# A change to a kernel

A Trainium2 kernel in raw Bass. Each change is traced through the code before it is run; then its result is given, and at the end why.

## The inputs

From the reference program:

~~~python
kernel_name = 'mk_xattn_ffn_d4_seqx_r8_e91ff7'
~~~

The reference program's inputs, by name, type and shape:

~~~text
x: float32 [128, 64, 128]
ctx_1024: float32 [128, 64, 128]
mask_Bx1xSxS2_if1: int32 [128, 1, 64, 64]
mask_Bx1x1xS2_bk0: bool [128, 1, 1, 64]
mask_Bx1xSxS2_ik1: int32 [128, 1, 64, 64]
mask_BxSxS2_ik1: int32 [128, 64, 64]
L0_xattn_W_q: float32 [128, 128]
L0_xattn_b_q: float32 [128]
L0_xattn_W_k: float32 [128, 128]
L0_xattn_b_k: float32 [128]
L0_xattn_W_v: float32 [128, 128]
L0_xattn_b_v: float32 [128]
L0_xattn_W_o: float32 [128, 128]
L0_xattn_b_o: float32 [128]
L0_ffn_gate_w: float32 [128, 8]
L0_ffn_gate_b: float32 [8]
L0_ffn_expert_w: float32 [8, 128, 128]
L0_ffn_expert_b: float32 [8, 128]
L1_xattn_Wq: float32 [128, 128]
L1_xattn_Wk: float32 [128, 128]
L1_xattn_Wv: float32 [128, 128]
L1_xattn_Wo: float32 [128, 128]
L1_xattn_rel_bias: float32 [16, 32]
L1_ffn_gate_w: float32 [2, 128]
L1_ffn_w1: float32 [2, 128, 512]
L1_ffn_b1: float32 [2, 512]
L1_ffn_w2: float32 [2, 512, 128]
L1_ffn_b2: float32 [2, 128]
L1_ffn_sw1: float32 [128, 512]
L1_ffn_sb1: float32 [512]
L1_ffn_sw2: float32 [512, 128]
L1_ffn_sb2: float32 [128]
L2_xattn_Wq: float32 [128, 128]
L2_xattn_bq: float32 [128]
L2_xattn_Wk: float32 [128, 128]
L2_xattn_bk: float32 [128]
L2_xattn_Wv: float32 [128, 128]
L2_xattn_bv: float32 [128]
L2_xattn_Wo: float32 [128, 128]
L2_xattn_bo: float32 [128]
L2_ffn_router_w: float32 [7, 128]
L2_ffn_routing_bias: float32 [7]
L2_ffn_sw1: float32 [352, 128]
L2_ffn_sw2: float32 [128, 352]
L2_ffn_sw3: float32 [352, 128]
L2_ffn_ew1: float32 [7, 352, 128]
L2_ffn_ew2: float32 [7, 128, 352]
L2_ffn_ew3: float32 [7, 352, 128]
L3_xattn_gamma: float32 [128]
L3_xattn_beta: float32 [128]
L3_ffn_Wq: float32 [4, 128, 128]
L3_ffn_bq: float32 [4, 128]
L3_ffn_Wk: float32 [4, 128, 128]
L3_ffn_bk: float32 [4, 128]
L3_ffn_Wv: float32 [4, 128, 128]
L3_ffn_bv: float32 [4, 128]
L3_ffn_Wg1: float32 [128, 128]
L3_ffn_bg1: float32 [128]
L3_ffn_Wg2: float32 [128, 4]
L3_ffn_bg2: float32 [4]
L3_ffn_Wo: float32 [128, 128]
L3_ffn_bo: float32 [128]
~~~

## The kernel

This version passes the check below. Parts that the changes do not touch are left out, as marked.

~~~python
from contextlib import ExitStack
import itertools
import math
import numpy as np
import concourse.bass as bass
from concourse import mybir
ALU = mybir.AluOpType
ACT = mybir.ActivationFunctionType
AX = mybir.AxisListType
F32 = mybir.dt.float32
F32R = mybir.dt.float32r
BF16 = mybir.dt.bfloat16
I32 = mybir.dt.int32
U8 = mybir.dt.uint8
P = 128
S = 64
B2 = 2
H = 16
DH = P // H
# ... lines 20 to 25 stand in the diff
        if last is not None:
            n = min(n, last)
        if n <= 0:
            return
    eng.wait_ge(sem, n)
def run_steps(eng, count, depth, ring, step):
    for i in range(count + depth):
# ... lines 33 to 43 left out
def allocate(c, nc, ctx, NT):
    c.nc, c.NT = nc, NT
    c.sb = lambda name, shape, dt=F32: ctx.enter_context(nc.sbuf_tensor(name, shape, dt))
# ... lines 47 to 51 left out
    c.ident = c.sb("ident", [P, P])
    c.ident_bf = c.sb("ident_bf", [P, P], BF16)
    c.head_of_row = c.sb("head_of_row", [P, 4])
    c.batch_of_row = c.sb("batch_of_row", [P, P], BF16)
def load_x(c, x_dram, parts, sems, rel=None, first=None):
    NT = c.NT
# ... lines 58 to 60 left out
    with ExitStack() as ctx:
# ... lines 62 to 90 left out
        def _(pool):
            run = chain(pool, made)
            run(pool.memset(c.ident[:, :], 0.0))
            run(pool.affine_select(out=c.ident[:, :], in_=c.ident[:, :], compare_op=ALU.not_equal, fill=1.0,
                                   base=0, pattern=[[-1, P]], channel_multiplier=1))
            run(pool.tensor_copy(c.ident_bf[:, :], c.ident[:, :]))
# ... lines 97 to 136 left out
def spread_relative(sp, rel, spread):
    for b in range(B2):
        sp.dma_start(rel["bias"][S * b:S * b + S, :, :],
                     bass.AP(rel["scratch"].tensor, 0, [[1, S], [2 * S, H], [1, S]])).then_inc(spread, 16)
def split_relative(pool, rel, spread, made):
    bias, high, parts = rel["bias"], rel["high"], rel["parts"]
    pool.wait_ge(spread, 16 * B2)
    pool.tensor_copy(parts[0:S, :, :], bias[0:S, :, :]).then_inc(made, 1)
    pool.tensor_copy(high[S:P, :, :], bias[S:P, :, :]).then_inc(made, 1)
    pool.wait_ge(made, 2)
    pool.tensor_tensor(parts[S:P, :, :], bias[S:P, :, :], high[S:P, :, :], ALU.subtract).then_inc(made, 1)
    pool.wait_ge(made, 3)
class Scales:
    def __init__(self, c, name, sems, den=None, times=None, tiles=None):
        self.tiles = slice(0, tiles or c.NT)
# ... lines 152 to 185 left out
    def scalar(self, act):
        c = self.c
        if self.times is not None:
            dst, src, factor = self.times
            act.activation(dst, src, ACT.Copy, scale=factor).then_inc(self.times_made, 1)
# ... lines 191 to 208 left out
def attention(c, name, sems, w, mask=None, key_mask=False, rel=None, scale=1.0, ctxT=None, q_bias=None, k_bias=None,
              v_bias_col=None, out_bias=None, moe=None, out=None, late=(), times=None, ready=None, gates=None,
              split=None):
    nc, NT = c.nc, c.NT
    DEPTH = 8
    masked = mask is not None
    with ExitStack() as ctx:
        sb = lambda n, shape, dt=F32: ctx.enter_context(nc.sbuf_tensor(f"{name}_{n}", shape, dt))
        pb = lambda n, shape: ctx.enter_context(nc.psum_tensor(f"{name}_{n}", shape, F32))
        sem = lambda n: sems(f"{name}_{n}")
        xhat = sb("xhat", [P, RING, P])
        xT = sb("xT", [P, RING, P])
# ... lines 221 to 224 left out
        ctx_sb = None if moe else sb("ctxT", [P, RING, P])
# ... lines 226 to 230 left out
        less = sb("less_max", [P, 2, H, S])
        PT = sb("probs_T", [P, 2, 8, P])
# ... lines 233 to 237 left out
            M_raw = sb("mask_raw", [P, RING, MC, S], U8 if key_mask else I32)
            Mb = sb("mask_bias", [P, RING, MC, S], BF16)
        psS = pb("S", [P, 4, 512])
# ... lines 241 to 243 left out
        psO = pb("O", [P, 512])
        ON, Y = 256, 256
        ctx_loaded = [] if moe else [sem(f"ctx_loaded{r}") for r in range(RING)]
        mask_loaded = [sem(f"mask_loaded{r}") for r in range(RING)] if masked else []
        xhat_made, xT_done, xT_kept = sem("xhat_made"), sem("xT_done"), sem("xT_kept")
        qk_done, qk_kept, v_done, v_kept = sem("qk_done"), sem("qk_kept"), sem("v_done"), sem("v_kept")
        wide_made, mask_made, s_done = sem("wide_made"), sem("mask_made"), sem("s_done")
        max_made, less_made = sem("max_made"), sem("less_made")
        pt0_done, pt1_done, pt0_kept, pt1_kept = sem("pt0_done"), sem("pt1_done"), sem("pt0_kept"), sem("pt1_kept")
        o_done, rden_made, on_made = sem("o_done"), sem("rden_made"), sem("on_made")
# ... lines 254 to 258 left out
        if split:
            W = split[0].shape[1]
# ... lines 261 to 279 left out
        def _(sp):
            def step(i, r):
# ... lines 282 to 290 left out
                for u, s in at(i, r, 0):
                    if not moe:
                        wait(sp, v_done, u - 3)
                        sp.dma_start(ctx_sb[:, s, :], ctxT[:, bass.ds(u * P, P)]).then_inc(ctx_loaded[s], 16)
                    if masked:
                        wait(sp, mask_made, u - 3)
                        for g in range(4):
                            if key_mask:
                                sp.dma_start(M_raw[32 * g:32 * g + B2, s, 0, :], mask[bass.ds(u * B2, B2), :]
                                             ).then_inc(mask_loaded[s], 16)
                            else:
                                sp.dma_start(M_raw[32 * g:32 * g + 32, s, :, :],
                                             mask[bass.ds(u * P, P), :].rearrange("(c i) k -> i c k", c=4)
                                             ).then_inc(mask_loaded[s], 16)
# ... lines 305 to 323 left out
        def _(pool):
# ... lines 325 to 331 left out
            def step(i, r):
                if masked:
                    for u, s in at(i, r, 2):
                        wait(pool, mask_loaded[s], turns(u, s, 64))
                        wait(pool, s_done, u - 3)
# ... lines 337 to 339 left out
                for u, s in at(i, r, 3):
                    wait(pool, qk_kept, u + 1)
                    wait(pool, s_done, u - 3)
# ... lines 343 to 368 left out
        def _(pe):
            def transposed(u, s, half):
                for gj in range(4):
                    h = 8 * half + 2 * gj
                    mm = pe.transpose(psPT[:, P * gj:P * gj + P],
                                      less[:, s % 2, h:h + 2, :].rearrange("p h k -> p (h k)"), c.ident[:, :])
                return mm
            def step(i, r):
# ... lines 377 to 379 left out
                for u, s in at(i, r, 4):
# ... lines 381 to 385 left out
                    for b in range(B2):
                        for h in range(2):
# ... lines 388 to 390 left out
                            mm = pe.matmul(o.rearrange("p (g d) -> p g d", d=DH), src[:, b * S:b * S + S],
                                           wv.rearrange("k (g h d) -> k g h d", g=8, h=2)[:, :, h, :],
                                           start=b == 0, stop=True, skip_group_check=True)
                    mm.then_inc(v_done, 1)
                for u, s in at(i, r, 4):
# ... lines 396 to 416 left out
                    for g in range(4):
                        for b in range(B2):
                            mm = pe.matmul(psS[S * b:S * b + S, g, 0:256],
# ... lines 420 to 422 left out
                    mm.then_inc(s_done, 1)
                for u, s in at(i, r, 1):
# ... lines 425 to 427 left out
                    pe.transpose(psTY[:, 0:P], xhat[:, s, :], c.ident[:, :]).then_inc(xT_done, 1)
                for u, s in at(i, r, 7):
                    wait(pe, on_made, u + 1)
                    pe.transpose(psO[:, ON:ON + P], On[:, s, :], c.ident[:, :]).then_inc(oT_done, 1)
# ... lines 432 to 435 left out
                for u, s in at(i, r, 2):
# ... lines 437 to 441 left out
                    if moe:
                        wait(pe, wc_made, u + 1)
                        for o in (0, P):
                            for b in range(B2):
                                mm = pe.matmul(psQKV[:, o + S * b:o + S * b + S], Wc[:, s, b, o:o + P],
                                               xT[:, s, S * b:S * b + S], start=o == 0 and b == 0, stop=True,
                                               skip_group_check=True)
                    else:
                        pe.matmul(psQKV[:, 0:P], w["q"][:, 0, :], xT[:, s, :], start=True, stop=True,
                                  skip_group_check=True)
                        mm = pe.matmul(psQKV[:, P:2 * P], w["k"][:, 0, :], ctx_sb[:, s, :], start=False, stop=True,
                                       skip_group_check=True)
                    mm.then_inc(qk_done, 1)
                for u, s in at(i, r, 6):
# ... lines 456 to 458 left out
                    for gj in range(8):
                        for q in (0, 2, 1, 3):
                            rows = slice(32 * q, 32 * q + 32)
                            mm = pe.matmul(psO[rows, 18 * gj:18 * gj + 18], PT[:, s % 2, gj, rows],
# ... lines 463 to 465 left out
                    mm.then_inc(o_done, 1)
                for u, s in at(i, r, 7):
# ... lines 468 to 470 left out
                    pe.matmul(psTY[:, Y:Y + P], oT[:, s, :], w["o"][:, :], start=True, stop=True,
                              skip_group_check=True).then_inc(y_done, 1)
# ... lines 473 to 477 left out
        def _(act):
            if scales:
                scales.scalar(act)
            def step(i, r):
# ... lines 482 to 486 left out
                for u, s in at(i, r, 4):
# ... lines 488 to 490 left out
                    wait(act, o_done, u - 3)
# ... lines 492 to 501 left out
                for u, s in at(i, r, 7):
# ... lines 503 to 512 left out
                    else:
                        act.activation(oT[:, s, :], psO[:, ON:ON + P], ACT.Copy).then_inc(oT_kept, 1)
                if not moe:
                    for u, s in at(i, r, 1):
                        wait(act, xT_done, u + 1)
                        wait(act, qk_done, u - 3)
                        act.activation(xT[:, s, :], psTY[:, 0:P], ACT.Copy).then_inc(xT_kept, 1)
                for u, s in at(i, r, 5):
                    wait(act, o_done, u - 1)
# ... lines 522 to 524 left out
                for u, s in at(i, r, 2):
                    wait(act, qk_done, u + 1)
                    wait(act, s_done, u - 3)
                    wait(act, wide_made, u - 3)
                    qd, kd = still, flat
                    if moe:
                        for b in range(B2):
                            cols = slice(S * b, S * b + S)
                            act.activation(qd[:, s, cols], psQKV[:, cols], ACT.Identity, scale=scale,
                                           bias=moe["q_bias"][:, bass.ds(B2 * u + b, 1)])
                            last = act.activation(kd[:, s, cols], psQKV[:, P + S * b:P + S * b + S], ACT.Identity,
                                                  bias=moe["k_bias"][:, bass.ds(B2 * u + b, 1)])
                        last.then_inc(qk_kept, 1)
                    elif q_bias is not None:
                        scales.ready(act, u, True)
                        act.activation(qd[:, s, :], psQKV[:, 0:P], ACT.Identity, scale=scale, bias=q_bias)
                        act.activation(kd[:, s, :], psQKV[:, P:2 * P], ACT.Identity, bias=k_bias).then_inc(qk_kept, 1)
                    else:
                        act.activation(qd[:, s, :], psQKV[:, 0:P], ACT.Copy)
                        act.activation(kd[:, s, :], psQKV[:, P:2 * P], ACT.Copy).then_inc(qk_kept, 1)
# ... lines 545 to 645 left out
def linear_attention(c, name, sems, w, mask, scale, ctxT, q_bias, k_bias, v_bias, out_bias, times):
    nc, NT = c.nc, c.NT
    DEPTH = 8
    FILL = 1e-9
    with ExitStack() as ctx:
        sb = lambda n, shape, dt=F32: ctx.enter_context(nc.sbuf_tensor(f"{name}_{n}", shape, dt))
        pb = lambda n, shape: ctx.enter_context(nc.psum_tensor(f"{name}_{n}", shape, F32))
        sem = lambda n: sems(f"{name}_{n}")
        xhat, xT = sb("xhat", [P, RING, P]), sb("xT", [P, RING, P])
        ctx_sb = sb("ctxT", [P, RING, P])
# ... lines 656 to 658 left out
        M_raw = sb("mask_raw", [P, RING, S], I32)
        W = sb("weights", [P, RING, H, S])
        X, mark = sb("X", [P, 2, P]), sb("mark", [P, 1])
        psS, psX = pb("S", [P, 4, 512]), pb("psX", [P, B2, 512])
        psTQK, psVY = pb("TQK", [P, 512]), pb("VY", [P, 512])
        Q, K, Y = P, 2 * P, P
        ctx_loaded = [sem(f"ctx_loaded{r}") for r in range(RING)]
        mask_loaded = [sem(f"mask_loaded{r}") for r in range(RING)]
        cleared, xhat_made, xT_done, xT_kept = sem("cleared"), sem("xhat_made"), sem("xT_done"), sem("xT_kept")
        v_done, v_kept, qk_done, qk_kept = sem("v_done"), sem("v_kept"), sem("qk_done"), sem("qk_kept")
        wide_made, s_done = sem("wide_made"), sem("s_done")
# ... lines 670 to 707 left out
        def _(pe):
            def step(i, r):
# ... lines 710 to 714 left out
                for u, s in at(i, r, 4):
                    wait(pe, wide_made, u + 1)
                    for g in range(4):
                        for b in range(B2):
                            mm = pe.matmul(psS[S * b:S * b + S, g, 0:256],
# ... lines 720 to 732 left out
                for u, s in at(i, r, 2):
                    wait(pe, v_kept, u)
                    wait(pe, ctx_loaded[s], turns(u, s))
                    pe.matmul(psVY[:, 0:P], ctx_sb[:, s, :], w["v"][:, 0, :], start=True, stop=True,
                              skip_group_check=True).then_inc(v_done, 1)
                for u, s in at(i, r, 6):
# ... lines 739 to 741 left out
                    pe.matmul(psVY[:, Y:Y + P], X[:, s % 2, :], w["o"][:, :], start=True, stop=True,
                              skip_group_check=True).then_inc(y_done, 1)
                for u, s in at(i, r, 2):
                    wait(pe, xT_kept, u + 2, NT)
                    pe.matmul(psTQK[:, K:K + P], w["k"][:, 0, :], ctx_sb[:, s, :], start=True, stop=True,
                              skip_group_check=True)
                    pe.matmul(psTQK[:, Q:Q + P], w["q"][:, 0, :], xT[:, s, :], start=False, stop=True,
                              skip_group_check=True).then_inc(qk_done, 1)
                for u, s in at(i, r, 5):
                    if u >= NT - 3:
                        wait(pe, v_kept, u + 1)
                    for j in range(4):
                        for g in range(4):
                            for b in range(B2):
                                mm = pe.matmul(psX[32 * g:32 * g + 32, b, 0:S],
# ... lines 757 to 853 left out
class Front:
    def __init__(self, c, name, ctx, sems, extra=0):
        nc = c.nc
        self.c = c
        self.xhat = ctx.enter_context(nc.sbuf_tensor(name + "_xhat", [P, 2, GT, P + extra], F32))
        self.xh = ctx.enter_context(nc.sbuf_tensor(name + "_xh", [P, 2, N4], F32R))
        self.xl = ctx.enter_context(nc.sbuf_tensor(name + "_xl", [P, 2, N4], F32R))
        self.psT = ctx.enter_context(nc.psum_tensor(name + "_psT", [P, N4], F32))
# ... lines 862 to 902 left out
        mm = pe.matmul(psR[WIDE * j:WIDE * j + WIDE, 0:P], wide[:, :], xT[:, P * j:P * j + P], start=True, stop=True,
                       skip_group_check=True, tile_position=(0, WIDE * j))
    return mm
def gate_logits(c, name, sems, gate, bias, E, r):
    nc, NT, NG = c.nc, c.NT, c.NT // GT
    with ExitStack() as ctx:
        xT = ctx.enter_context(nc.sbuf_tensor(name + "_xT", [P, 2, N4], F32))
# ... lines 910 to 993 left out
def chosen_gates(c, name, sems, k, gate, bias, expert_w, expert_b, rel, E=8, THRESHOLD=0.1):
    nc, NT, NG = c.nc, c.NT, c.NT // GT
    CT = P // E
    CG, NC = CT // GT, NT // CT
    STEPS = NG + 8
    with ExitStack() as ctx:
        sb = lambda n, shape, dt=F32: ctx.enter_context(nc.sbuf_tensor(f"{name}_{n}", shape, dt))
        sem = lambda n: sems(f"{name}_{n}")
        staged = sb("staged", [P, E, P])
        xhat, xT, red = sb("xhat", [P, 2, GT, P]), sb("xT", [P, 2, N4]), sb("red", [P, 2, CT])
        psT = ctx.enter_context(nc.psum_tensor(name + "_psT", [P, 2, N4], F32))
        psL = ctx.enter_context(nc.psum_tensor(name + "_psL", [P, NC, N4], F32))
        psR = ctx.enter_context(nc.psum_tensor(name + "_psR", [P, N4], F32))
        wide, rowsT = sb("gate_wide", [P, WIDE]), sb("rows_T", [P, 2, P])
        widened, r_done, r_kept = sem("widened"), sem("r_done"), sem("r_kept")
        psW = ctx.enter_context(nc.psum_tensor(name + "_psW", [P, N4], F32))
# ... lines 1010 to 1087 left out
        def _(dve):
            scales.vector(dve)
            run = chain(dve, gates)
            for i in range(STEPS):
# ... lines 1092 to 1108 left out
                for q in chunk(i, CG + 3):
                    L, R = logits(q), red[:, q % 2, :]
# ... lines 1111 to 1118 left out
                for q in chunk(i, CG + 5):
                    L, R = logits(q), red[:, q % 2, :]
# ... lines 1121 to 1124 left out
                for q in chunk(i, CG + 6):
                    L, R = logits(q), red[:, q % 2, :]
# ... lines 1127 to 1134 left out
def soft_moe(c, name, sems, k, later, E=8, HALF=4):
    nc, NT = c.nc, c.NT
    NP, CT = NT // 2, P // E
    with ExitStack() as ctx:
        sem = lambda n: sems(f"{name}_{n}")
        psA = ctx.enter_context(nc.psum_tensor(name + "_psA", [P, 2, HALF, P], F32))
        psD = ctx.enter_context(nc.psum_tensor(name + "_psD", [P, 4, HALF, P], F32))
        psB = ctx.enter_context(nc.psum_tensor(name + "_psB", [P, 2, GT, P], F32))
        parts = ctx.enter_context(nc.sbuf_tensor(name + "_parts", [P, 4, HALF, P], F32))
# ... lines 1144 to 1229 left out
def routed_relu(c, name, sems, gd, w1, b1, w2, out_bias, sorted_x=None, HC=4):
    nc, NT, NG = c.nc, c.NT, c.NT // GT
    UNITS = 3 * HC
    with ExitStack() as ctx:
        f = Front(c, name, ctx, sems)
        sb = lambda n, shape, dt=F32: ctx.enter_context(nc.sbuf_tensor(f"{name}_{n}", shape, dt))
        pb = lambda n, shape: ctx.enter_context(nc.psum_tensor(f"{name}_{n}", shape, F32))
        sem = lambda n: sems(f"{name}_{n}")
# ... lines 1238 to 1241 left out
        psD, psH, psY, psO = pb("D", [P, N4]), pb("H", [P, 2, N4]), pb("Y", [P, 2, N4]), pb("O", [P, N4])
# ... lines 1243 to 1245 left out
        used, y_done, y_kept, o_done = sem("used"), sem("y_done"), sem("y_kept"), sem("o_done")
# ... lines 1247 to 1251 left out
        at = steps_of(NG)
# ... lines 1253 to 1260 left out
        def _(pe):
            def second(u, s, q):
# ... lines 1263 to 1265 left out
                mm = products(pe, psY[:, s, :], w2[0][:, q, :], w2[1][:, q, :], hh[:, q % 3, :], hl[:, q % 3, :],
                              first=q == 0, last=q == UNITS - 1)
                mm.then_inc(used, 1)
            def step(i, r):
                for q in range(UNITS):
# ... lines 1271 to 1283 left out
                    for u, s in at(i, r, 2):
                        if q < 3:
                            second(u, s, q + UNITS - 3)
                        if q == 4:
                            wait(pe, y_kept, u + 1)
                            wait(pe, summed, u * GT)
                            for k in range(GT):
                                mm = pe.transpose(psO[:, P * k:P * k + P], ysb[:, s, P * k:P * k + P],
                                                  c.ident[:, :])
                            mm.then_inc(o_done, 1)
# ... lines 1294 to 1302 left out
        def _(act):
            def step(i, r):
                for q in range(UNITS):
# ... lines 1306 to 1312 left out
                    for u, s in at(i, r, 2):
                        if q == 2:
                            wait(act, used, u * UNITS + UNITS)
                            wait(act, o_done, u - 1)
                            act.activation(ysb[:, s, :], psY[:, s, :], ACT.Identity, bias=out_bias).then_inc(y_kept, 1)
                    for u, s in at(i, r, 0):
                        if q == 0:
                            wait(act, f.xT_done, u - 1)
                        for k in ((0,), (1, 2), (), (3,))[q] if q < 4 else ():
                            t = u * GT + k
                            last = act.activation(f.xhat[:, s, k, :], c.x[:, t, :], ACT.Identity,
                                                  bias=c.nmr[:, bass.ds(t, 1)], scale=c.rstd[:, bass.ds(t, 1)])
# ... lines 1325 to 1352 left out
        def _(dve):
            def step(i, r):
                for q in range(UNITS):
# ... lines 1356 to 1364 left out
                    for u, s in at(i, r, 2):
                        if q == 7:
                            wait(dve, o_done, u + 1)
# ... lines 1368 to 1395 left out
def clear_sorted(sp, sorted_x, zero, spare, cleared, PARTS=4):
# ... lines 1397 to 1403 left out
def route_tokens(c, name, sems, r, E):
    nc, NT = c.nc, c.NT
    NR = r.groups
    MOST = -(-NT * P // N4)
    with ExitStack() as ctx:
        sb = lambda n, shape, dt=F32: ctx.enter_context(nc.sbuf_tensor(f"{name}_{n}", shape, dt))
        sem = lambda n: sems(f"{name}_{n}")
# ... lines 1411 to 1414 left out
        before, one = sb("before", [P, P], BF16), sb("one", [P, P], BF16)
# ... lines 1416 to 1419 left out
        psW = ctx.enter_context(nc.psum_tensor(name + "_psW", [P, NT * E], F32))
# ... lines 1421 to 1425 left out
        L = c.logits[:, :, 0:E]
# ... lines 1427 to 1458 left out
        def _(dve):
# ... lines 1460 to 1470 left out
            dve.tensor_copy(r.own[:, :], psI[:, 0:1]).then_inc(own_kept, 1)
# ... lines 1472 to 1506 left out
def swiglu(c, name, sems, r, IP, E):
    nc, NT = c.nc, c.NT
# ... lines 1509 to 1512 left out
    with ExitStack() as ctx:
        f = Front(c, name, ctx, sems, 1)
        sb = lambda n, shape, dt=F32: ctx.enter_context(nc.sbuf_tensor(f"{name}_{n}", shape, dt))
        pb = lambda n, shape: ctx.enter_context(nc.psum_tensor(f"{name}_{n}", shape, F32))
        sem = lambda n: sems(f"{name}_{n}")
# ... lines 1518 to 1522 left out
        psA, psG, psY, psO = pb("A", [P, 2, N4]), pb("G", [P, 2, N4]), pb("Y", [P, 2, N4]), pb("O", [P, N4])
        a_done, a_kept, h_made = sem("a_done"), sem("a_kept"), sem("h_made")
        hh_made, hl_made, used = sem("hh_made"), sem("hl_made"), sem("used")
        y_kept, o_done, o_kept = sem("y_kept"), sem("o_done"), sem("o_kept")
# ... lines 1527 to 1532 left out
        at = steps_of(NG)
# ... lines 1534 to 1567 left out
        def _(pool):
# ... lines 1569 to 1576 left out
            def step(i, r_):
                for q in range(IC):
# ... lines 1579 to 1588 left out
                    if q == 1:
                        for g, u, s in own_at(i, r_, 2):
# ... lines 1591 to 1593 left out
                            pool.tensor_copy(token[:, g % TR, :], f.xhat[:, s, :, P].bitcast(I32)
# ... lines 1595 to 1607 left out
        def _(pe):
            def step(i, r_):
                for q in range(IC):
                    for u, s in at(i, r_, 2):
# ... lines 1612 to 1619 left out
                        for ps, o in ((psA, 0), (psG, IP)):
                            cols = slice(o + q * P, o + q * P + P)
                            mm = products(pe, ps[:, z, :], wu_h[:, cols], wu_l[:, cols], f.xh[:, s, :], f.xl[:, s, :])
                        mm.then_inc(a_done, 1)
                    for u, s in at(i, r_, 3):
# ... lines 1625 to 1628 left out
                        cols = slice(2 * IP + q * P, 2 * IP + q * P + P)
                        products(pe, psY[:, s, :], wu_h[:, cols], wu_l[:, cols], hh[:, q, :], hl[:, q, :],
                                 first=q == 0, last=q == IC - 1).then_inc(used, 1)
                    if q == 1:
                        for u, s in at(i, r_, 1):
# ... lines 1634 to 1636 left out
                            for k in range(GT):
                                src = f.xhat[:, s, k, 0:P] if routed(u) else r.xhat[:, u * GT + k, 0:P]
                                mm = pe.transpose(f.psT[:, P * k:P * k + P], src, c.ident[:, :])
                            mm.then_inc(f.xT_done, 1)
                        for u, s in at(i, r_, 4):
                            wait(pe, y_kept, u + 1)
                            wait(pe, o_kept, u)
                            for k in range(GT):
                                mm = pe.transpose(psO[:, P * k:P * k + P], yT[:, s, P * k:P * k + P], c.ident[:, :])
                            mm.then_inc(o_done, 1)
            run_all(pe, step)
        @block.scalar
        def _(act):
            def step(i, r_):
                for q in range(IC):
# ... lines 1652 to 1656 left out
                    for u, s, p in before(i, r_, q):
# ... lines 1658 to 1660 left out
                        act.activation(hh[:, p, :], h[:, p, :], ACT.Copy).then_inc(hh_made, 1)
                    if q == 0:
                        for u, s in at(i, r_, 4):
                            wait(act, used, u * IC + IC)
                            wait(act, o_done, u - 1)
                            act.activation(yT[:, s, :], psY[:, s, :], ACT.Copy).then_inc(y_kept, 1)
# ... lines 1667 to 1672 left out
        def _(dve):
            def step(i, r_):
# ... lines 1675 to 1689 left out
                for g, u, s in own_at(i, r_, 4):
                    wait(dve, o_done, u + 1)
                    wait(dve, y_stored[s], (g - s) * 8 * GT)
                    dve.tensor_copy(y_out[:, s].rearrange("p t d -> p (t d)"), psO[:, :]).then_inc(o_kept, 1)
                for u, s in shared_at(i, r_, 4):
                    wait(dve, o_done, u + 1)
                    for k in range(GT):
                        t = u * GT + k
                        last = dve.scalar_tensor_tensor(out=c.x[:, t, :], in0=psO[:, P * k:P * k + P],
# ... lines 1699 to 1704 left out
class RootScales:
# ... lines 1706 to 1738 left out
    def seed(self, dve, n):
        self.behind(dve, n, 3)
        dve.tensor_scalar(self.root.bitcast(I32), self.var.bitcast(I32), -0.5, float(0x5F3759DF), ALU.mult, ALU.add
# ... lines 1742 to 1758 left out
def gather_attention(c, name, sems, r, ctx_dram, ctxT, mask, gamma, beta, scale):
    nc, NT = c.nc, c.NT
    GR, GO = 8, 16
    LAST = 20
    with ExitStack() as octx:
        o_all = octx.enter_context(nc.sbuf_tensor(name + "_o_all", [P, NT, P + 1], F32))
        with ExitStack() as ctx:
            sb = lambda n, shape, dt=F32: ctx.enter_context(nc.sbuf_tensor(f"{name}_{n}", shape, dt))
# ... lines 1767 to 1776 stand in the diff
            new_tmp = sb("new_tmp", [P, 5, GO])
            psX, psS, psP, psO = (pb("X", [P, 2, 512]), pb("S", [P, 2, 512]), pb("P", [P, 2, 512]),
# ... lines 1779 to 1785 stand in the diff
            mb_made, s_done, max_made = sem("mb_made"), sem("s_done"), sem("max_made")
            p_made, pT_done, pT_kept, o_done = sem("p_made"), sem("pT_done"), sem("pT_kept"), sem("o_done")
            o_kept, o_stats, o_scales = sem("o_kept"), sem("o_stats"), sem("o_scales")
            x_based, o_normed, o_normed_dve, o_scaled = (sem("x_based"), sem("o_normed"), sem("o_normed_dve"),
                                                         sem("o_scaled"))
            x_new, x_new_stats, new_scales = sem("x_new"), sem("x_new_stats"), sem("new_scales")
            groups = lambda v, size: lambda u: v[:, u:u + size]
            of_x = RootScales(name + "_x", sems, lambda u: xs, tmp, groups(c.rstd, GR), groups(c.nmr, GR), scales_made,
# ... lines 1794 to 1802 left out
            def group_at(i, lag, size=GR):
# ... lines 1804 to 1808 left out
            def turns(u):
                return (u // RING + 1) * 16
            @block.sync
            def _(sp):
                for i in range(-2 * GR, NT + LAST):
                    for u, n in group_at(i, -2 * GR):
                        sp.dma_start(r.xhat[:, u:u + GR, 0:P],
# ... lines 1816 to 1822 stand in the diff
                        wait(sp, s_done, u - 3)
# ... lines 1824 to 1834 stand in the diff
                        x4 = c.x[:, u:u + GT, :]
                        pool.tensor_tensor(x4, x4, beta.unsqueeze(1).broadcast_to([P, GT, P]), ALU.add
                                           ).then_inc(x_based, 1)
                    for u, n in four_at(i, 43):
                        pool.wait_ge(o_normed, (n + 1) * (GT - 1))
                        pool.wait_ge(o_normed_dve, n + 1)
                        x4, o4 = c.x[:, u:u + GT, :], o_all[:, u:u + GT, 0:P]
                        pool.tensor_tensor(o4, o4, gamma.unsqueeze(1).broadcast_to([P, GT, P]), ALU.mult
                                           ).then_inc(o_scaled, 1)
                        pool.wait_ge(o_scaled, n + 1)
                        pool.wait_ge(x_based, n + 1)
                        pool.tensor_tensor(x4, x4, o4, ALU.add).then_inc(x_new, 1)
# ... lines 1847 to 1880 stand in the diff
                        pe.transpose(psX[:, u % 2, 0:P], xhat[:, s, :], c.ident[:, :]).then_inc(xT_done, 1)
            @block.scalar
            def _(act):
                for i in range(NT + 40):
# ... lines 1885 to 1891 stand in the diff
                        wait(act, s_done, u - 3)
                        act.activation(xT[:, s, :], psX[:, u % 2, 0:P], ACT.Copy).then_inc(xT_kept, 1)
# ... lines 1894 to 1900 stand in the diff
                    for u, s in at(i, 11):
                        wait(act, scales_made, u // GR + 1)
                        wait(act, xT_done, u - 3)
                        act.activation(xhat[:, s, :], c.x[:, u, :], ACT.Identity, bias=c.nmr[:, u:u + 1],
                                       scale=c.rstd[:, u:u + 1]).then_inc(xhat_made, 1)
                    for u, s in at(i, 39):
                        if u % GT == GT - 1:
                            continue
                        wait(act, o_scales, u // GO + 1)
                        act.activation(o_all[:, u, 0:P], o_all[:, u, 0:P], ACT.Identity, bias=o_nmr[:, u:u + 1],
                                       scale=o_rstd[:, u:u + 1]).then_inc(o_normed, 1)
            @block.vector
            def _(dve):
                for i in range(NT + 47):
                    for u, n in group_at(i, 8):
                        wait(dve, x_stats, u + GR)
# ... lines 1917 to 1923 left out
                    for which, lag, size in ((of_x, 9, GR), (of_o, 37, GO), (of_new, 61, GO)):
                        for u, n in group_at(i, lag, size):
                            which.squared(dve, n, 0)
                    for which, lag, size in ((of_x, 10, GR), (of_o, 38, GO), (of_new, 62, GO)):
                        for u, n in group_at(i, lag, size):
                            which.refined(dve, u, n, 1)
                    for u, s in at(i, 0):
                        if u % GR == 0:
                            dve.wait_ge(y_loaded[u // GR], 16)
# ... lines 1933 to 1935 left out
                    for which, lag, size in ((of_x, 8, GR), (of_o, 36, GO), (of_new, 60, GO)):
                        for u, n in group_at(i, lag, size):
                            which.between(dve, n)
                    for which, lag, size in ((of_x, 9, GR), (of_o, 37, GO), (of_new, 61, GO)):
                        for u, n in group_at(i, lag, size):
                            which.scaled(dve, n, 0)
                    for which, lag, size in ((of_x, 10, GR), (of_o, 38, GO), (of_new, 62, GO)):
# ... lines 1943 to 1947 left out
                    for which, lag, size in ((of_x, 8, GR), (of_o, 36, GO), (of_new, 60, GO)):
                        for u, n in group_at(i, lag, size):
                            which.total(dve, n)
                    for which, lag, size in ((of_x, 9, GR), (of_o, 37, GO), (of_new, 61, GO)):
                        for u, n in group_at(i, lag, size):
                            which.refined(dve, u, n, 0)
                    for which, lag, size in ((of_x, 10, GR), (of_o, 38, GO), (of_new, 62, GO)):
                        for u, n in group_at(i, lag, size):
                            which.scaled(dve, n, 2)
                    for u, s in at(i, 0):
                        wait(dve, x_summed, u + 1)
                        dve.bn_stats(xs[:, u % GR, :], c.x[:, u, :]).then_inc(x_stats, 1)
                    for which, lag, size in ((of_x, 8, GR), (of_o, 36, GO), (of_new, 60, GO)):
                        for u, n in group_at(i, lag, size):
                            which.variance(dve, n)
                    for which, lag, size in ((of_x, 9, GR), (of_o, 37, GO), (of_new, 61, GO)):
                        for u, n in group_at(i, lag, size):
                            which.squared(dve, n, 1)
                    for which, lag, size in ((of_x, 10, GR), (of_o, 38, GO), (of_new, 62, GO)):
                        for u, n in group_at(i, lag, size):
                            which.refined(dve, u, n, 2)
# ... lines 1969 to 1975 stand in the diff
                            which.seed(dve, n)
                    for which, lag, size in ((of_x, 9, GR), (of_o, 37, GO), (of_new, 61, GO)):
                        for u, n in group_at(i, lag, size):
                            which.scaled(dve, n, 1)
                    for which, lag, size in ((of_x, 10, GR), (of_o, 38, GO), (of_new, 62, GO)):
                        for u, n in group_at(i, lag, size):
# ... lines 1982 to 1989 stand in the diff
                        wait(dve, o_scales, u // GO + 1)
                        dve.tensor_scalar(o_all[:, u, 0:P], o_all[:, u, 0:P], o_rstd[:, u:u + 1], o_nmr[:, u:u + 1],
                                          ALU.mult, ALU.add).then_inc(o_normed_dve, 1)
                    for u, s in at(i, 44):
                        wait(dve, x_new, u // GT + 1)
                        dve.bn_stats(c.stats[:, u, :], c.x[:, u, :]).then_inc(x_new_stats, 1)
                dve.wait_ge(new_scales, NT // GO)
def gate_constants(pool, moe, made, E):
# ... lines 1998 to 2000 left out
    for b in range(B2):
        for half in range(B2):
            run(pool.memset(moe["mean_of"][S * half:S * half + S, b:b + 1], 1.0 / S if half == b else 0.0))
# ... lines 2004 to 2007 left out
def mixture_gates(c, name, sems, wg1, bg1, wg2, bg2, bias_w, moe, scale, E=4, TOP_K=2):
    nc, NT = c.nc, c.NT
    NB = B2 * NT
    with ExitStack() as ctx:
        sb = lambda n, shape, dt=F32: ctx.enter_context(nc.sbuf_tensor(f"{name}_{n}", shape, dt))
        pb = lambda n, shape: ctx.enter_context(nc.psum_tensor(f"{name}_{n}", shape, F32))
        sem = lambda n: sems(f"{name}_{n}")
        mean_of, every, mean_rstd, earlier, place = (moe[n] for n in ("mean_of", "every", "mean_rstd", "earlier",
                                                                       "place"))
# ... lines 2017 to 2021 left out
        at, last, first = sb("at", [NB, E]), sb("last", [NB, 1]), sb("first", [NB, 1])
        two, part = sb("two", [NB, 2]), sb("part", [NB, E])
        psP, psH, psL, psW, psB = (pb("P", [P, 512]), pb("Hd", [P, 512]), pb("L", [P, 512]), pb("W", [P, 512]),
# ... lines 2025 to 2034 left out
        def _(dve):
# ... lines 2036 to 2045 left out
            run(dve.tensor_reduce(red[:, :], lg[:, :], AX.X, ALU.max))
# ... lines 2047 to 2049 left out
            run(dve.tensor_tensor(tie[:, :, :], other, mine, ALU.is_equal))
            run(dve.tensor_tensor(tie[:, :, :], tie[:, :, :], earlier[:, :, :], ALU.mult))
            run(dve.tensor_tensor(pair[:, :, :], pair[:, :, :], tie[:, :, :], ALU.add))
            run(dve.tensor_reduce(rank[:, :], pair[:, :, :], AX.X, ALU.add))
# ... lines 2054 to 2056 left out
            run(dve.tensor_reduce(last[:, :], at[:, :], AX.X, ALU.max))
            run(dve.tensor_reduce(first[:, :], at[:, :], AX.X, ALU.add))
# ... lines 2059 to 2062 left out
            run(dve.tensor_reduce(red[:, :], w[:, :], AX.X, ALU.add))
# ... lines 2064 to 2066 left out
            for j, where in enumerate((first, last)):
                run(dve.scalar_tensor_tensor(out=part[:, :], in0=place[:, :], scalar=where[:, 0:1], in1=w[:, :],
                                             op0=ALU.is_equal, op1=ALU.mult))
                run(dve.tensor_reduce(two[:, j:j + 1], part[:, :], AX.X, ALU.add))
            dve.tensor_copy(two[:, :], two[:, :]).then_inc(two_made, 1)
            dve.wait_ge(at_spread, 1)
            run(dve.tensor_copy(moe["at"][:, :, :].rearrange("p j b -> p (j b)"), psA[:, 0:2 * NB]))
            dve.wait_ge(two_spread, 1)
            run(dve.tensor_copy(moe["two"][:, :, :].rearrange("p j b -> p (j b)"), psP[:, 0:2 * NB]))
# ... lines 2076 to 2082 left out
        def _(pe):
            pe.wait_ge(spread_made, 1)
            pe.matmul(psP[:, 0:P], mean_nmr[:, :, :, :].rearrange("p q k b -> p (q k b)"), every[:, :], start=True,
                      stop=False, skip_group_check=True)
            pe.wait_ge(spread_made, 2)
            for t in range(NT):
                q = t % 4
                mm = pe.matmul(psP[32 * q:32 * q + 32, 0:P], mean_rstd[:, 32 * t:32 * t + 32], c.x[:, t, :],
                               start=False, stop=t >= NT - 4, skip_group_check=True, tile_position=(0, 32 * q))
            mm.then_inc(pooled_done, 1)
            pe.wait_ge(rows_kept, 1)
            pe.transpose(psW[:, 0:P], rows[:, :], c.ident[:, :]).then_inc(turned, 1)
# ... lines 2095 to 2099 left out
            for j, where in enumerate((first, last)):
                mm = pe.matmul(psA[:, j * NB:(j + 1) * NB], where[:, 0:1].broadcast_to([NB, P]), c.ident[0:NB, 0:NB],
                               start=True, stop=True, skip_group_check=True)
            mm.then_inc(at_spread, 1)
            pe.wait_ge(two_made, 1)
            for j in range(2):
                mm = pe.matmul(psP[:, j * NB:(j + 1) * NB], two[:, j:j + 1].broadcast_to([NB, P]),
                               c.ident[0:NB, 0:NB], start=True, stop=True, skip_group_check=True)
            mm.then_inc(two_spread, 1)
            pe.wait_ge(w_made, 1)
            pe.transpose(psW[0:E, 0:NB], w[:, :], c.ident[0:NB, 0:NB]).then_inc(pe_done, 1)
            pe.wait_ge(wT_made, 1)
            for j in range(3):
                mm = pe.matmul(psB[:, j * P:j * P + NB], bias_w[:, j, :], wT[:, :], start=j == 0, stop=True,
                               skip_group_check=True)
            mm.then_inc(pe_done, 1)
        @block.scalar
        def _(act):
            act.wait_ge(pooled_done, 1)
            act.activation(rows[:, :], psP[:, 0:P], ACT.Copy).then_inc(rows_kept, 1)
            act.wait_ge(turned, 1)
            act.activation(pooled[:, :].rearrange("p (k q b) -> p q k b", q=4, b=B2),
                           psW[:, 0:P].rearrange("p (q k b) -> p q k b", q=4, b=B2), ACT.Copy).then_inc(act_done, 1)
            act.wait_ge(pe_done, 1)
            act.activation(hidden[:, :], psH[:, 0:NB], ACT.Relu, bias=bg1).then_inc(act_done, 1)
            act.wait_ge(exp_in, 1)
            act.activation(lg[:, :], lg[:, :], ACT.Exp).then_inc(act_done, 1)
def store_x(c, out, sems):
    NT = c.NT
# ... lines 2129 to 2142 left out
def program(nc, a, out, NT, stages):
    with ExitStack() as outer:
# ... lines 2145 to 2159 left out
            def sb(n, shape, dt=F32):
                return ctx.enter_context(nc.sbuf_tensor(f"{name}_w_{n}", shape, dt))
# ... lines 2162 to 2174 left out
            def sb(n, shape, dt=F32):
                return c.sb(f"{name}_w_{n}", shape, dt)
# ... lines 2177 to 2195 left out
                   "bias": sb("rel_bias", [P, H, S]), "high": sb("rel_high", [P, H, S], F32R),
# ... lines 2197 to 2249 left out
            moe = {"two": sb("two", [P, 2, B2 * NT]), "at": sb("at", [P, 2, B2 * NT], I32),
                   "q_bias": sb("q_bias", [P, P]), "k_bias": sb("k_bias", [P, P]),
                   "v_bias": sb("v_bias", [P, P]),
                   "mean_of": sb("mean_of", [P, B2]), "every": sb("every", [P, P]),
                   "mean_rstd": sb("mean_rstd", [P, NT // 4 * (P + B2)]),
                   "earlier": sb("earlier", [B2 * NT, E, E]), "place": sb("place", [B2 * NT, E])}
# ... lines 2256 to 2259 left out
        if "L0a" in stages:
            w, bq, bk, bv, bo, bqs = L0a_set
            attention(c, "L0a", sems, w, mask=a["mask0"], scale=SC, ctxT=a["ctx_T"],
# ... lines 2263 to 2278 left out
        if "L1a" in stages:
# ... lines 2280 to 2291 left out
            attention(c, "L1a", sems, w, mask=a["mask1"], key_mask=True, rel=rel, ctxT=a["ctx_T"],
# ... lines 2293 to 2388 left out
    I = inp["L2_ffn_sw1"].shape[0]
# ... lines 2390 to 2410 left out
~~~

## The check

Each version is built for the chip and then run in the instruction-level simulator with its race detector on. The run must end, and the outputs must be finite and agree with the reference within bounds. A version can fail by a data race, a semaphore race, a deadlock, NaN or inf, wrong values, a read of memory that it has not written, or a refusal by the build. The simulator fills memory that was never written with NaN and refuses most reads of bytes that still belong to an earlier tile.

## Change 1, to the kernel above

~~~diff
--- before.py
+++ after.py
@@ -20,6 +20,7 @@
 RING = 4
 EPS = 1e-5
 MASKED = -(2.0 ** 100)
+APART = -(2.0 ** 120)
 IN_RANGE = "at most four places of 384 columns, added up from products of 0 or 1 with 0, 384, 768 and 1152"
 def wait(eng, sem, n, last=None):
     if isinstance(n, int):
@@ -1767,10 +1768,10 @@
             pb = lambda n, shape: ctx.enter_context(nc.psum_tensor(f"{name}_{n}", shape, F32))
             sem = lambda n: sems(f"{name}_{n}")
             xhat, xT = sb("xhat", [P, RING, P]), sb("xT", [P, RING, P])
-            kT, v = sb("ctxT", [P, RING, P]), sb("ctx", [S, RING, B2, P + 1])
-            m_raw, mb = sb("mask_raw", [P, GR, S], I32), sb("mask_bias", [P, NT, S], BF16)
+            kT, v = sb("ctxT", [P, RING, P]), sb("ctx", [P, RING, P + 1])
+            m_raw, mb = sb("mask_raw", [P, GR, S], I32), sb("mask_bias", [P, 2, GR, P], BF16)
             less = sb("less_max", [P, RING])
-            pr, prT = sb("probs", [P, RING, S]), sb("probs_T", [S, RING, P])
+            pr, prT = sb("probs", [P, RING, P]), sb("probs_T", [P, RING, P])
             xs, tmp = sb("x_stats", [P, GR, 6]), sb("x_tmp", [P, 5, GR])
             os, o_tmp = sb("o_stats", [P, GO, 6]), sb("o_tmp", [P, 5, GO])
             o_rstd, o_nmr = sb("o_rstd", [P, NT]), sb("o_nmr", [P, NT])
@@ -1779,7 +1780,7 @@
                                   pb("O", [P, 2, 512]))
             k_loaded = [sem(f"ctxT_loaded{q}") for q in range(RING)]
             v_loaded = [sem(f"ctx_loaded{q}") for q in range(RING)]
-            m_loaded, ones_made = sem("mask_loaded"), sem("ones_made")
+            m_loaded, ones_made, apart_made = sem("mask_loaded"), sem("ones_made"), sem("apart_made")
             y_loaded = [sem(f"y_loaded{q}") for q in range(NT // GR)]
             x_summed, x_stats, scales_made = sem("x_summed"), sem("x_stats"), sem("scales_made")
             xhat_made, xT_done, xT_kept = sem("xhat_made"), sem("xT_done"), sem("xT_kept")
@@ -1816,7 +1817,7 @@
                                      r.token_y[u * P:(u + GR) * P, :].rearrange("(t p) d -> p t d", p=P)
                                      ).then_inc(y_loaded[n], 16)
                     for u, n in group_at(i, 2):
-                        wait(sp, mb_made, n)
+                        wait(sp, mb_made, 2 * n)
                         sp.dma_start(m_raw[:, :, :], mask[u * P:(u + GR) * P, :].rearrange("(t p) k -> p t k", p=P)
                                      ).then_inc(m_loaded, 16)
                     for u, s in at(i, 8):
@@ -1824,11 +1825,13 @@
                         sp.dma_start(kT[:, s, :], ctxT[:, u * P:(u + 1) * P]).then_inc(k_loaded[s], 16)
                     for u, s in at(i, 12):
                         wait(sp, o_done, u - 3)
-                        sp.dma_start(v[:, s, :, 0:P], ctx_dram[u * P:(u + 1) * P, :].rearrange("(b t) d -> t b d", b=B2)
-                                     ).then_inc(v_loaded[s], 16)
+                        sp.dma_start(v[:, s, 0:P], ctx_dram[u * P:(u + 1) * P, :]).then_inc(v_loaded[s], 16)
             @block.gpsimd
             def _(pool):
-                pool.memset(v[:, :, :, P:P + 1], 1.0).then_inc(ones_made, 1)
+                for b in range(B2):
+                    pool.memset(mb[S * b:S * b + S, :, :, S * (1 - b):S * (1 - b) + S], APART).then_inc(apart_made, 1)
+                pool.wait_ge(apart_made, B2)
+                pool.memset(v[:, :, P:P + 1], 1.0).then_inc(ones_made, 1)
                 for i in range(NT + 44):
                     for u, n in four_at(i, 16):
                         pool.wait_ge(xhat_made, u + GT)
@@ -1847,34 +1850,27 @@
             @block.tensor
             def _(pe):
                 pe.wait_ge(ones_made, 1)
+                pe.wait_ge(apart_made, B2)
                 for i in range(NT + LAST):
                     for u, s in at(i, 16):
                         wait(pe, p_made, u + 1)
                         wait(pe, pT_kept, u - 1)
-                        pe.transpose(psP[0:S, u % 2, 0:P], pr[:, s, :], c.ident[:, :]).then_inc(pT_done, 1)
+                        pe.transpose(psP[:, u % 2, 0:P], pr[:, s, :], c.ident[:, :]).then_inc(pT_done, 1)
                     for u, s in at(i, 14):
-                        wait(pe, mb_made, u // GR + 1)
+                        wait(pe, mb_made, 2 * (u // GR + 1))
                         wait(pe, p_made, u - 1)
                         wait(pe, k_loaded[s], turns(u))
                         wait(pe, xT_kept, u + 1)
-                        for b in range(B2):
-                            half = slice(S * b, S * b + S)
-                            pe.matmul(psS[half, u % 2, 0:S], c.ident_bf[:, half], mb[:, u, :],
-                                      start=True, stop=False, skip_group_check=True)
-                        for b in range(B2):
-                            half = slice(S * b, S * b + S)
-                            mm = pe.matmul(psS[half, u % 2, 0:S], xT[:, s, half], kT[:, s, half],
-                                           start=False, stop=True, skip_group_check=True)
-                        mm.then_inc(s_done, 1)
+                        pe.matmul(psS[:, u % 2, 0:P], c.ident_bf[:, :], mb[:, u // GR % 2, u % GR, :],
+                                  start=True, stop=False, skip_group_check=True)
+                        pe.matmul(psS[:, u % 2, 0:P], xT[:, s, :], kT[:, s, :],
+                                  start=False, stop=True, skip_group_check=True).then_inc(s_done, 1)
                     for u, s in at(i, 18):
                         wait(pe, pT_kept, u + 1)
                         wait(pe, v_loaded[s], turns(u))
                         wait(pe, o_kept, u - 1)
-                        for b in range(B2):
-                            half = slice(S * b, S * b + S)
-                            mm = pe.matmul(psO[half, u % 2, 0:P + 1], prT[:, s, half], v[:, s, b, :],
-                                           start=True, stop=True, skip_group_check=True)
-                        mm.then_inc(o_done, 1)
+                        pe.matmul(psO[:, u % 2, 0:P + 1], prT[:, s, :], v[:, s, :],
+                                  start=True, stop=True, skip_group_check=True).then_inc(o_done, 1)
                     for u, s in at(i, 12):
                         wait(pe, xhat_made, u + 1)
                         wait(pe, xT_kept, u - 1)
@@ -1885,7 +1881,7 @@
                     for u, s in at(i, 15):
                         wait(act, max_made, u + 1)
                         wait(act, pT_done, u - 3)
-                        act.activation(pr[:, s, :], psS[:, u % 2, 0:S], ACT.Exp, bias=less[:, s:s + 1]
+                        act.activation(pr[:, s, :], psS[:, u % 2, 0:P], ACT.Exp, bias=less[:, s:s + 1]
                                        ).then_inc(p_made, 1)
                     for u, s in at(i, 13):
                         wait(act, xT_done, u + 1)
@@ -1894,7 +1890,7 @@
                     for u, s in at(i, 17):
                         wait(act, pT_done, u + 1)
                         wait(act, o_done, u - 3)
-                        act.activation(prT[:, s, :], psP[0:S, u % 2, 0:P], ACT.Copy).then_inc(pT_kept, 1)
+                        act.activation(prT[:, s, :], psP[:, u % 2, 0:P], ACT.Copy).then_inc(pT_kept, 1)
                     for u, s in at(i, 19):
                         wait(act, o_done, u + 1)
                         act.activation(o_all[:, u, :], psO[:, u % 2, 0:P + 1], ACT.Copy).then_inc(o_kept, 1)
@@ -1969,7 +1965,7 @@
                     for u, s in at(i, 14):
                         wait(dve, s_done, u + 1)
                         wait(dve, p_made, u - 3)
-                        dve.tensor_reduce(less[:, s:s + 1], psS[:, u % 2, 0:S], AX.X, ALU.max, negate=True
+                        dve.tensor_reduce(less[:, s:s + 1], psS[:, u % 2, 0:P], AX.X, ALU.max, negate=True
                                           ).then_inc(max_made, 1)
                     for which, lag, size in ((of_x, 8, GR), (of_o, 36, GO), (of_new, 60, GO)):
                         for u, n in group_at(i, lag, size):
@@ -1982,8 +1978,11 @@
                             which.shift(dve, u, n)
                     for u, n in group_at(i, 11):
                         wait(dve, m_loaded, 16 * (n + 1))
-                        dve.tensor_scalar(mb[:, u:u + GR, :], m_raw[:, :, :], 0.0, MASKED, ALU.is_equal, ALU.mult
-                                          ).then_inc(mb_made, 1)
+                        wait(dve, s_done, u - GR)
+                        for b in range(B2):
+                            own = slice(S * b, S * b + S)
+                            dve.tensor_scalar(mb[own, n % 2, :, own], m_raw[own, :, :], 0.0, MASKED, ALU.is_equal,
+                                              ALU.mult).then_inc(mb_made, 1)
                     for u, s in at(i, 39):
                         if u % GT < GT - 1:
                             continue
~~~

### Trace

1. Hunks in order.
- Constant `APART = -(2.0 ** 120)` is added.
- `v` becomes [P, RING, P+1]; `mb` becomes [P, 2, GR, P] BF16, two slots; `pr` and `prT` become [P, RING, P].
- Semaphore `apart_made` is added.
- SP: the `m_raw` load waits `mb_made` 2n instead of n.
- SP: `v[:, s, 0:P]` is loaded without rearrange. Pool: two memsets of `mb`, a wait on `apart_made`, the ones column of `v`.
- PE: waits `apart_made` B2; full transpose into `psP`; one mask matmul and one score matmul into `psS[:, u % 2, 0:P]`; one matmul into `psO`; `mb_made` wait becomes 2*(u//GR+1).
- ACT: Exp over 0:P.
- ACT: copy of `psP` over all partitions.
- DVE: max over 0:P.
- DVE: new `wait(dve, s_done, u - GR)`, two `tensor_scalar` per group into `mb[own, n % 2, :, own]`.

2. Space. `v` per partition falls from 4*2*129*4 = 4128 to 2064 bytes. `mb` is now 2*8*128*2 = 4096 bytes, against NT*128 before. `pr` grows from 1024 to 2048. `prT` keeps 2048. The only growth, 1024 bytes in `pr`, is small. Every PSUM output stays in one bank: at most 129 fp32 columns of 512.

3. Counts of `mb_made`. Each group now increments twice, so groups 0..n give 2(n+1). PE for tile u needs group u//GR: u=0..7 waits 2, u=8 waits 4, u=16 waits 6, the last group waits 2*NT/GR, which is the total. SP reloading `m_raw` for group n needs both reads of group n-1: 2n, with n=0 returning early in `wait`, n=1 waiting 2, n=2 waiting 4. All increments come from DVE, whose queue the Trainium skill (PSUM — Partial Sum Buffer) calls strict FIFO, and each target is a full even count. The counts agree.

4. Reuse of an `mb` slot. Can group n overwrite slot n%2 while PE reads group n-2? With u = 8n, group n-2 covers tiles u-16..u-9, done when `s_done` reaches u-8 = u-GR. n=0: -8, skipped; n=1: 0, skipped, slot 1 is unread; n=2: waits 8, tiles 0..7 done. `s_done` rides on the second matmul, and the same page states that matmuls complete in program order, so the mask matmul is covered. The new wait closes this.

5. Deadlock from that wait? The bodies of `group_at` and `at` are left out; the lag is read as i = u + lag. DVE at i = 8n+11 waits for tile 8n-9. At i = 8n+10 DVE already ran `wait(dve, s_done, u + 1)` for tile 8n-4, a larger count. For n=2, 8 is needed and 13 was already seen. The wait adds no new edge. SP at i = 8n+2 waits for DVE's step 8(n-1)+11, the same pairing as before. No cycle appears.

6. Who writes `mb` before PE reads it? Pool writes `mb[0:64, :, :, 64:128]` and `mb[64:128, :, :, 0:64]` in both slots. DVE writes `mb[0:64, n%2, :, 0:64]` and `mb[64:128, n%2, :, 64:128]`. Together they cover every element of a slot. PE waits `apart_made` 2 before its loop and `mb_made` per tile. All bytes read are written and ordered.

7. Pool memsets against DVE writes of `mb`: no printed wait on `apart_made` stands on DVE. Do the bytes overlap? Partitions 0..63: row t of slot q starts at byte (q*8+t)*256; DVE writes bytes 0..127 of the row, pool bytes 128..255. Partitions 64..127: the reverse. The element sets are disjoint, though interleaved along the free axis, so no byte is written by both. An indirect order may also exist: DVE at i=0 waits `y_loaded`, which does not pass through pool. For group 0 the case rests on disjointness alone. How finely the race detector resolves strided patterns is not printed, and the Trainium skill does not say.

8. Neighbours on pool. The two memsets touch different partitions; the third touches `v` and follows `pool.wait_ge(apart_made, B2)`. Both waits on `apart_made` ask for the full count 2, so no partial set of increments meets them. The ones column `v[:, :, P:P + 1]` is disjoint from the DMA target `v[:, s, 0:P]`; PE waits `ones_made` and `v_loaded[s]`. The reload keeps `wait(sp, o_done, u - 3)`: tile 4 waits 1, tile 0 done. One DMA per tile still adds 16, matching `turns(u)`.

9. Neighbours on DVE. The two `tensor_scalar` write different partitions, and read `m_raw[own]`, which neither writes. Each has one SBUF input; input and output start on the same partition, 0 or 64. Dtypes I32 to BF16 with two fp32 immediates are legal. Shapes match: [64, 8, 64] on both sides.

10. Operands on PE. Mask matmul: `c.ident_bf` [128,128] BF16 and `mb[:, q, t, :]` [128,128] BF16, output [128,128]. Score matmul: `xT`, `kT` [128,128] F32. `start=True` on the first clears the bits of bank u%2 on all four quadrants and writes columns 0:128; the second adds on the same columns. The transpose takes `pr[:, s, :]` [128,128] into `psP[:, u % 2, 0:P]`. The output matmul takes `prT` [128,128] and `v` [128,129]. The removed loops held no waits; `s_done` and `o_done` still rise once per tile, so `p_made` u-1, `pT_kept` u-1 and `o_kept` u-1 still guard banks u%2.

11. Values. out[m, k] = mb[m, k] + sum over d of xT[d, m]*kT[d, k]. Query m in half b meets its own keys in columns `own` with the old mask, and foreign keys with APART. -2^120 is a power of two inside the exponent range that bf16 shares with fp32, so it is exact and finite. The identity products are 0 or 1 times a finite value, giving no NaN. A normal row: max is a score, foreign columns give exp(about -2^120) = 0. A fully masked row: own columns round to -2^100, the max is -2^100, own columns give exp(0) = 1 as before, foreign columns give -2^120 + 2^100, finite, so 0. The sum in column P counts only own keys.

12. Layout of `v`. Before, `(b t) d -> t b d` put row b*64+t at `v[t, s, b]`. Now partition b*64+t holds that row, and `kT` column b*64+t is the same token. `prT[k, m]` = `pr[m, k]`, so the contraction over 128 keys adds zeros for the foreign half to finite loaded values. The result equals the earlier per-half products. ACT writes all of `pr[:, s, :]` and `prT[:, s, :]` before PE reads them, under `p_made` u+1 and `pT_kept` u+1.

13. Weighing. Counts, slot reuse, coverage and values all close. The riskiest new access is DVE's rewrite of `mb[own, n % 2, :, own]`: against PE it is closed by `wait(dve, s_done, u - GR)`, and against the pool memsets by the disjoint column ranges of step 7, which carry the remaining risk of a reported race. The version is expected to pass.

Verdict before the run: it passes the check (chance of passing: 84 in 100).

### Result

The version passed the check. It also gave the right result on a Trainium2 chip.

## Why change 1 passed

A near version failed with a data race:

~~~text
RaceCondition: Serialization hazard (Pool instruction with Q7 core 0 writing SBUF partitions 64-79 then Pool instruction with Q7 core 4 writing SBUF partitions 64-79): the earlier instruction is Pool instruction #1112 and engine Pool is only synchronized with Pool instructions through #1110 when the current instruction issues; two Q7 cores both reading, or both writing, the same 16 SBUF partitions at the same time can corrupt data and hang the Pool engine (seen on trn2 hardware). Make the Pool engine wait for the earlier instruction's completion before it issues the current one.
Earlier instruction:
[cut]
~~~

From that version to this one:

~~~diff
--- before.py
+++ after.py
@@ -1831,4 +1831,5 @@
                 for b in range(B2):
                     pool.memset(mb[S * b:S * b + S, :, :, S * (1 - b):S * (1 - b) + S], APART).then_inc(apart_made, 1)
+                pool.wait_ge(apart_made, B2)
                 pool.memset(v[:, :, P:P + 1], 1.0).then_inc(ones_made, 1)
                 for i in range(NT + 44):
~~~

The new pool code runs three memsets in a row: `mb[0:64]`, `mb[64:128]`, then `pool.memset(v[:, :, P:P + 1], 1.0)` over all 128 partitions. The line that keeps it right is `pool.wait_ge(apart_made, B2)`: the count 2 means both `mb` memsets have completed before the `v` memset issues.

Without that line, the message names two Pool instructions writing partitions 64-79, first through Q7 core 0, then through core 4. The earlier instruction is cut. The pair is likely the second `mb` memset (partitions 64-127) and the `v` memset, where core 4 owns 64-79.

The deciding rule comes from the message: two Q7 cores writing the same 16 partitions at once is a hazard, though `mb` and `v` share no bytes. The Trainium skill (GPSIMD Engine Reference) states that consecutive Pool instructions are no barrier between cores.

In the earlier kernel the `v` memset was the first pool instruction of that block, with no `mb` memset before it. The two `mb` memsets cover disjoint partitions. The near version on a chip: not run.

The trace in hindsight. Step 8 touched the deciding place, noting that the third memset "follows `pool.wait_ge(apart_made, B2)`", but never said what that wait prevents: two Q7 cores writing the same partitions. Step 13 ranked DVE's rewrite of `mb` as riskiest and left this wait unnamed. Steps 3, 4 and 11 recount correctly. Step 5 rested on the left-out bodies of `at` and `group_at`, and step 4's u = 8n on `group_at`. The pass settles step 7's doubt: the detector reported nothing for the interleaved, disjoint pool and DVE writes of `mb`.

To carry over. When a GpSimd write on a partition range starting at 64 is added directly before another GpSimd write covering those partitions through other Q7 cores (here one starting at partition 0), check for a wait that proves the first one complete, or an explicit drain, between them, even if the two write different tensors.
